# A change to a kernel

A Trainium2 kernel in raw Bass. Each change is traced through the code before it is run; then its result is given, and at the end why.

## The inputs

The reference program's inputs, by name, type and shape:

~~~text
x: float32 [8, 128, 256]
ctx_2048: float32 [8, 128, 256]
L0_attn_Wq: float32 [2048, 256]
L0_attn_Wk: float32 [512, 256]
L0_attn_Wv: float32 [512, 256]
L0_attn_Wo: float32 [256, 2048]
L0_xattn_ssm_kernel: float32 [16, 256]
L0_xattn_D: float32 [16]
L0_ffn_W_gate: float32 [16, 256]
L0_ffn_W_qkv: float32 [768, 256]
~~~

## The kernel

This version passes the check below. Parts that the changes do not touch are left out, as marked.

~~~python
import concourse.bass as bass
from concourse import mybir
from contextlib import ExitStack
FP32 = mybir.dt.float32
BF16 = mybir.dt.bfloat16
FP32R = mybir.dt.float32r
ALU = mybir.AluOpType
ACT = mybir.ActivationFunctionType
AX = mybir.AxisListType
P = 128
NB = 8
D = 256
C = D // P
NG = 4
HG = 4
NH = NG * HG
NS = 2
BH = NB // NS
TOK = BH * P
UNITS = NG * NS
XH = 16
HD = 8
NPAIR = HD * (HD + 1) // 2
PAIR_AT = [sum(HD - e for e in range(d)) for d in range(HD)]
FH = 16
FD = 16
FB = P // FD
FC = 4
CW = FC * FD
YW = 32
GROUP = 32
EPS = 1e-5
CONV = 4
COLS = ["K", "Q0", "Q1", "Q2", "Q3", "V"]
FRONT = ["K", "Q0", "Q1", "Q2", "Q3", "V", "C0"]
BODY = ["K", "Q0", "Q1", "Q2", "Q3", "C1", "C2", "C3", "C0", "V"]
LAST = ["C1", "C2", "C3"]
ROPED = ["K", "Q0", "Q1", "Q2", "Q3"]
def decoder_kernel(nc, xt_d, x_d, wqkv_d, wo_d, toep_d, dcoef_d, ctx_d, wf_d, cos_d, sin_d, ident_d,
                   anti_d, causal_d, ties_d, out_d):
    ctx = ExitStack()
    with ctx:
        def sb(name, shape, dt=FP32):
            return ctx.enter_context(nc.sbuf_tensor(name, shape, dt))
        def sem(name):
            return ctx.enter_context(nc.semaphore(name))
# ... lines 47 to 63 left out
        ident = sb("ident", [P, P])
# ... lines 65 to 75 left out
        t_sin = sb("t_sin", [P, 2, TOK])
# ... lines 77 to 81 left out
        probT = sb("probT", [P, 2, HG * P])
# ... lines 83 to 94 left out
        prod = q_rope[:, :, :, :].rearrange("p n h t -> p n (h t)").rearrange(
            "p n (a j i) -> p n a j i", j=HD, i=HD)
        kblock = w_raw[:, :, D:2 * D]
        wf = sb("wf", [P, C, 3 * D + FH])
        qmix = rot[:, :, 0:D]
        mixT = t_cos[:, :, 0:D]
        x2T = k_rope[:, :, 0:D]
        qf = w_raw[:, :, 0:D].rearrange("p j (n t) -> p j n t", t=P)
        gate = sb("gate", [P, FH])
        gexp = sb("gexp", [P, FH])
        gneg = sb("gneg", [P, 1])
        gsum = sb("gsum", [P, 1])
        gprob = sb("gprob", [P, 1])
        gscore = sb("gscore", [P, FH])
        gbest = sb("gbest", [P, 1])
        chosen = sb("chosen", [P, FH])
        kv_masked = x_raw[:, 0, :].rearrange("p (n d h) -> p n d h", n=2, h=FH)
        kv_shared = sb("kv_shared", [P, 2, FD])
        krep = sb("krep", [P, 2 * (P + FD)])
        vext = sb("vext", [P, NB, YW])
        yT = vT[:, :]
        yden = sb("yden", [P, FH])
        ynorm = [own.rearrange("p (h d) -> p h d", d=FD) for own in (x_raw[:, 1, 0:D], x_raw[:, 1, D:2 * D])]
        bank = [ctx.enter_context(nc.psum_tensor(f"bank{i}", [P, 512], FP32)) for i in range(8)]
        proj_bank = [bank[0], bank[1]]
        score_bank = [bank[2], bank[3]]
        probT_bank, headT_bank = bank[4], bank[5]
        acc_bank = [bank[6], bank[7]]
        front_bank = dict(zip(FRONT, [bank[0], bank[1], bank[6], bank[7], bank[4], bank[0], bank[1]]))
        fscore_bank = [bank[4], bank[5], bank[3]]
        fprobT_bank = bank[2]
        mix_bank, tf_bank, kvf_bank, y_bank = bank[0], bank[1], bank[6], bank[7]
        in_xt = sem("in_xt")
        x_hi_done = sem("x_hi_done")
        x_lo_done = sem("x_lo_done")
        w_hi_done = sem("w_hi_done")
        w_lo_done = sem("w_lo_done")
        wo_hi_done = sem("wo_hi_done")
        wo_lo_done = sem("wo_lo_done")
        in_w_first = sem("in_w_first")
        in_w = sem("in_w")
        in_wo = sem("in_wo")
        in_trig = sem("in_trig")
        in_ident = sem("in_ident")
        in_toep = [sem("in_toep0"), sem("in_toep1")]
        in_skip = sem("in_skip")
        in_ctx = sem("in_ctx")
        in_x = sem("in_x")
        in_ffn = sem("in_ffn")
        mask_done = sem("mask_done")
        const_set = sem("const_set")
        toep_done = sem("toep_done")
        proj_done = sem("proj_done")
        rot_done = sem("rot_done")
# ... lines 149 to 170 left out
        ln3 = [sem(f"ln3_{n}") for n in ("sum", "stats", "aggr", "eps", "rstd", "out")]
# ... lines 172 to 183 left out
        qf_done = sem("qf_done")
        gneg_done = sem("gneg_done")
        gexp_done = sem("gexp_done")
        gprob_done = sem("gprob_done")
        gscore_done = sem("gscore_done")
        gbest_done = sem("gbest_done")
        chosen_done = sem("chosen_done")
        masked_done = sem("masked_done")
        shared_done = sem("shared_done")
        krep_done = sem("krep_done")
        vext_done = sem("vext_done")
        ksT_done = sem("ksT_done")
        kblock_done = sem("kblock_done")
        fscores_done = sem("fscores_done")
        fmax_done = sem("fmax_done")
        fexp_done = sem("fexp_done")
        fpt_done = sem("fpt_done")
        fptcopy_done = sem("fptcopy_done")
        yT_done = sem("yT_done")
        yT_copied = sem("yT_copied")
        y_done = sem("y_done")
        yden_done = sem("yden_done")
        ynorm_done = sem("ynorm_done")
        stored = sem("stored")
        def proj_count(u, i):
            return len(FRONT) + len(BODY) * u + i + 1
        def item_bank(i):
            return proj_bank[(len(FRONT) + i) % 2]
        def rope_count(u_next, name):
            return len(ROPED) * u_next + ROPED.index(name) + 1
        def rope_parity(j_next, name):
            return (len(ROPED) * j_next + ROPED.index(name)) % 2
        def two_back(eng, done, n, k):
            if k >= 2:
                eng.wait_ge(done, 4 * n + k - 1)
        def at_least(eng, done, n, back):
            if not (isinstance(n, int) and n < back):
                eng.wait_ge(done, n - back + 1)
        block = ctx.enter_context(nc.Block())
        def phase_a(eng, unit):
            for v in range(NG - 1):
                unit(v, 0, True, True)
                unit(v, 1, True, True)
            unit(NG - 1, 0, True, False)
            unit(NG - 1, 1, False, False)
        NEAR, FAR = range(0, HD // 2), range(HD // 2, HD)
        CLOSE, NEXT, LEFT, WIDE = range(0, 2), range(2, 3), range(3, 6), range(6, HD)
        def pair_products(eng, b, j, distances):
            q = qmix[:, j, :].rearrange("p (a i) -> p a i", i=HD)
            pr = prod[:, j, :, :, :].rearrange("p a j i -> p a (j i)")
            y = y36[:, b, :, :, :].rearrange("p c h n -> p (c h) n")
            for d in distances:
                at, n = PAIR_AT[d], HD - d
                last = eng.tensor_tensor(pr[:, :, d * HD:d * HD + (n - 1) * (HD + 1) + 1:HD + 1],
                                         y[:, :, at:at + n], q[:, :, 0:n], ALU.mult)
                if d:
                    last = eng.tensor_tensor(pr[:, :, d:d + (n - 1) * (HD + 1) + 1:HD + 1],
                                             y[:, :, at:at + n], q[:, :, d:HD], ALU.mult)
            return last
        @block.sync
        def _(sp):
            def load_toep(u, j):
                if not (isinstance(u, int) and u <= 1):
                    sp.wait_ge(proj_done, proj_count(u - 2, BODY.index("C3")))
                sp.dma_start(toep[:, j, :, :], toep_d[:, bass.ds(2 * u, 2), :]).then_inc(in_toep[j], 16)
            sp.dma_start(x_raw[:, :, :], xt_d[:, 0, :, :]).then_inc(in_xt, 16)
            sp.dma_start(cos[:, :], cos_d).then_inc(in_trig, 16)
            sp.dma_start(sin[:, :], sin_d).then_inc(in_trig, 16)
            sp.dma_start(ctxT[:, :, :, :], ctx_d).then_inc(in_ctx, 16)
            load_toep(0, 0)
            sp.dma_start(dcoef[:, :], dcoef_d).then_inc(in_skip, 16)
            sp.dma_start(anti[:, :], anti_d).then_inc(in_skip, 16)
            sp.dma_start(ident[:, :], ident_d).then_inc(in_ident, 16)
            sp.wait_ge(x_lo_done, 1)
            sp.dma_start(x_raw[:, :, :], xt_d[:, 1, :, :]).then_inc(in_xt, 16)
            sp.dma_start(wo_raw[:, :, :], wo_d[:, 0:HG, :]).then_inc(in_wo, 16)
            load_toep(1, 1)
            sp.dma_start(x[:, :, :], x_d).then_inc(in_x, 16)
            for v in range(NG - 1):
                sp.wait_ge(w_lo_done, 2 * v + 2)
                sp.dma_start(w_raw[:, :, :], wqkv_d[:, v + 1, :, :]).then_inc(in_w, 16)
                sp.wait_ge(wo_lo_done, v + 1)
                sp.dma_start(wo_raw[:, :, :], wo_d[:, bass.ds(HG * v + HG, HG), :]).then_inc(in_wo, 16)
                load_toep(2 * v + 2, 0)
                load_toep(2 * v + 3, 1)
            sp.dma_start(wf[:, :, :], wf_d).then_inc(in_ffn, 16)
            sp.dma_start(causal_raw[:, :], causal_d).then_inc(in_ffn, 16)
            sp.dma_start(ties[:, :], ties_d).then_inc(in_ffn, 16)
            for b in range(NB):
                sp.wait_ge(ln3[5], b + 1)
                sp.dma_start(out_d[b, :, :], x[:, b, :]).then_inc(stored, 16)
            sp.wait_ge(stored, 16 * NB)
        @block.tensor
        def _(pe):
            def project(j, name, out, first=False):
                col = COLS.index(name) * P
                for n, (wp, xp) in enumerate(((w_hi, x_hi), (w_hi, x_lo), (w_lo, x_hi))):
                    if first and n == 1:
                        pe.wait_ge(x_lo_done, 1)
                    if first and n == 2:
                        pe.wait_ge(w_lo_done, 1)
                    for c in range(C):
                        last = pe.matmul(out[:, :], wp[:, c, col:col + P], xp[:, j, c, :],
                                         start=(c + n == 0), stop=(c == C - 1 and n == 2))
                last.then_inc(proj_done, 1)
            def v_turn(u_next, out):
                pe.wait_ge(vT_done, u_next + 1)
                for b in range(BH):
                    last = pe.transpose(out[:, b * P:(b + 1) * P], vT[:, b * P:(b + 1) * P], ident[:, :])
                last.then_inc(v_turned, 1)
            def conv(j, i, bank_out):
                hh, lb = i // 2, i % 2
                out = bank_out[:, 0:NB * NPAIR]
                for m in range(lb + 1):
                    tap = (lb - m) * P
                    last = pe.matmul(out, toep[:, j, hh, tap:tap + P],
                                     kv[:, j, m, hh * NB:(hh + 1) * NB, :],
                                     start=(m == 0), stop=(m == lb))
                last.then_inc(proj_done, 1)
            def scores(u, j, k):
                if k == 0:
                    pe.wait_ge(rope_done, len(ROPED) * (u + 1))
                if isinstance(u, int) and 4 * u + k < 2:
                    pass
                else:
                    pe.wait_ge(exp_done, 4 * u + k - 1)
                for h in range(HG):
                    last = pe.matmul(score_bank[k % 2][:, h * P:(h + 1) * P],
                                     q_rope[:, j, h, k * P:(k + 1) * P],
                                     k_rope[:, j, k * P:(k + 1) * P], start=True, stop=True)
                last.then_inc(scores_done, 1)
# ... lines 315 to 343 left out
            def unit(v, j, has_next, has_more):
                u = 2 * v + j
                items = BODY if has_next else LAST
                def item(name):
# ... lines 348 to 357 left out
                    else:
                        if name == "K" and j == 0:
                            pe.wait_ge(x_lo_done, 2)
                        if name in ("K", "Q2") and j == 1:
                            pe.wait_ge(w_lo_done, 2 * v + (3 if name == "K" else 4))
                        project(1 - j, name, item_bank(i))
                def turn(k):
                    t = 4 * u + k
                    pe.wait_ge(norm_done, t + 1)
                    if k:
                        pe.wait_ge(ptcopy_done, t)
                    for h in range(HG):
                        last = pe.transpose(probT_bank[:, h * P:(h + 1) * P],
                                            prob[:, k % 2, h * P:(h + 1) * P], ident[:, :])
                    last.then_inc(pt_done, 1)
                def values(k):
                    t = 4 * u + k
                    if k == 0:
                        pe.wait_ge(v_done, u + 1)
                    pe.wait_ge(ptcopy_done, t + 1)
                    if k:
                        pe.wait_ge(head_lo_done, t)
                    pe.matmul(headT_bank[:, :], v_tok[:, j, k * P:(k + 1) * P], probT[:, k % 2, :],
                              start=True, stop=True).then_inc(pv_done, 1)
                def output(k):
                    t = 4 * u + k
# ... lines 384 to 453 left out
            def x1_turn(b, j):
                pe.wait_ge(ln1[4], b + 1)
                if b in (1, 2):
                    pe.wait_ge(qmix_done, b)
                elif b:
                    pe.wait_ge(x2copy_done, max(1, b - 2))
                for c in range(C):
                    last = pe.transpose(mix_bank[:, c * P:(c + 1) * P], x[:, b, c * P:(c + 1) * P],
                                        ident[:, :])
                last.then_inc(x1T_done, 1)
            def mix_turn(b, j):
                pe.wait_ge(mixT_done, b + 1)
                pe.wait_ge(qmix_done, min(b + 3, NB))
                for c in range(C):
                    last = pe.transpose(mix_bank[:, c * P:(c + 1) * P], mixT[:, j, c * P:(c + 1) * P],
                                        ident[:, :])
                last.then_inc(mix_done, 1)
            def x2_turn(b, j):
                pe.wait_ge(ln2[5], b + 1)
                for c in range(C):
                    last = pe.transpose(mix_bank[:, c * P:(c + 1) * P], x[:, b, c * P:(c + 1) * P],
                                        ident[:, :])
                last.then_inc(x2T_done, 1)
            def gate_project(b, j):
                pe.wait_ge(x2copy_done, b + 1)
                at_least(pe, kblock_done, b, 1)
                for c in range(C):
                    last = pe.matmul(tf_bank[:, D:D + FH], x2T[:, j, c * P:(c + 1) * P],
                                     wf[:, c, 3 * D:3 * D + FH], start=(c == 0), stop=(c == C - 1))
                last.then_inc(gate_mm_done, 1)
            def kv_project(b, j, c):
                if c == 0:
                    at_least(pe, masked_done, b, 1)
                    at_least(pe, ynorm_done, b, 3)
                last = pe.matmul(kvf_bank[:, :], x2T[:, j, c * P:(c + 1) * P], wf[:, c, D:3 * D],
                                 start=(c == 0), stop=(c == C - 1))
                if c == C - 1:
                    last.then_inc(kvf_done, 1)
            def query_project(b, j):
                pe.wait_ge(gate_done, b + 1)
                for n in range(C):
                    for c in range(C):
                        last = pe.matmul(tf_bank[:, n * P:(n + 1) * P], wf[:, c, n * P:(n + 1) * P],
                                         x2T[:, j, c * P:(c + 1) * P], start=(c == 0), stop=(c == C - 1))
                last.then_inc(qT_done, 1)
            def key_turn(b):
                pe.wait_ge(krep_done, b + 1)
                pe.wait_ge(qf_done, b + 1)
                for e in range(2):
                    last = pe.transpose(tf_bank[:, e * P:(e + 1) * P], krep[:, e * P:(e + 1) * P], ident[:, :])
                last.then_inc(ksT_done, 1)
            def fscores(b, j, pair):
                if pair == 0:
                    pe.wait_ge(kblock_done, b + 1)
                if 4 * b + 2 * pair > 1:
                    pe.wait_ge(fexp_done, 4 * b + 2 * pair - 1)
                both = (2 * pair, 2 * pair + 1)
                bank_of = [fscore_bank[(4 * b + c) % 3] for c in range(FC)]
                for c in both:
                    pe.matmul(bank_of[c][:, :].rearrange("p (h k) -> p h k", k=P), identb[:, :],
                              causal[:, :].unsqueeze(1).to_broadcast([P, 4, P]), start=True, stop=False)
                for n in range(C):
                    for c in both:
                        rows = slice(c * GROUP, (c + 1) * GROUP)
                        last = pe.matmul(bank_of[c][:, n * D:(n + 1) * D], qf[rows, j, n, :],
                                         kblock[rows, j, :], start=False, stop=(n == C - 1),
                                         tile_position=(c * GROUP, 0))
                        if n == C - 1:
                            last.then_inc(fscores_done, 1)
            def fturn(b, c):
                pe.wait_ge(fexp_done, 4 * b + c + 1)
                at_least(pe, fptcopy_done, 4 * b + c, 1)
                for h in range(4):
                    last = pe.transpose(fprobT_bank[:, h * P:(h + 1) * P],
                                        prob[:, c % 2, h * P:(h + 1) * P], ident[:, :])
                last.then_inc(fpt_done, 1)
            def fvalues(b, c):
                pe.wait_ge(fptcopy_done, 4 * b + c + 1)
                if c == 0:
                    pe.wait_ge(vext_done, b + 1)
                    at_least(pe, yT_copied, b, 1)
                for h in range(4):
                    last = pe.matmul(y_bank[h * YW:(h + 1) * YW, c * P:(c + 1) * P], vext[:, b, :],
                                     probT[:, c % 2, h * P:(h + 1) * P], start=True, stop=True,
                                     tile_position=(0, h * YW))
                if c == FC - 1:
                    last.then_inc(yT_done, 1)
            def y_turn(b):
                pe.wait_ge(yT_copied, b + 1)
                pe.wait_ge(masked_done, min(b + 3, NB))
                at_least(pe, ynorm_done, b, 1)
                for c in range(FC):
                    last = pe.transpose(kvf_bank[:, c * P:(c + 1) * P], yT[:, c * P:(c + 1) * P],
                                        ident[:, :])
                last.then_inc(y_done, 1)
            phase_a(pe, unit)
            key_turn(0)
            pe.wait_ge(mask_done, 1)
            fscores(0, 0, 0)
            x2_turn(1, 1)
            gate_project(1, 1)
            kv_project(1, 1, 0)
            fscores(0, 0, 1)
            pe.wait_ge(acc_done, 2 * UNITS)
            def seq(i):
                if 0 <= i < NB:
                    fturn(i, 0)
                if i == 0:
                    x1_turn(4, 0)
                if 1 <= i + 1 < NB:
                    kv_project(i + 1, (i + 1) % 2, 1)
                    query_project(i + 1, (i + 1) % 2)
                if 0 <= i - 1 < NB:
                    fvalues(i - 1, 3)
                if 2 <= i + 2 < NB:
                    mix_turn(i + 2, i % 2)
                if 0 <= i < NB:
                    fturn(i, 1)
                if 1 <= i + 1 < NB:
                    key_turn(i + 1)
                if 0 <= i < NB:
                    fvalues(i, 0)
                if 0 <= i - 1 < NB:
                    y_turn(i - 1)
                if 1 <= i + 1 < NB:
                    fscores(i + 1, (i + 1) % 2, 0)
                if 2 <= i + 2 < NB:
                    x2_turn(i + 2, i % 2)
                if 0 <= i < NB:
                    fturn(i, 2)
                    fvalues(i, 1)
                if 2 <= i + 2 < NB:
                    gate_project(i + 2, i % 2)
                if 5 <= i + 5 < NB:
                    x1_turn(i + 5, (i + 1) % 2)
                if 2 <= i + 2 < NB:
                    kv_project(i + 2, i % 2, 0)
                if 0 <= i < NB:
                    fturn(i, 3)
                    fvalues(i, 2)
                if 1 <= i + 1 < NB:
                    fscores(i + 1, (i + 1) % 2, 1)
            for i in range(NB + 1):
                seq(i)
        @block.scalar
        def _(act):
            act.dma_start(w_raw[:, :, 0:3 * P], wqkv_d[:, 0, :, 0:3 * P]).then_inc(in_w_first, 16)
            act.dma_start(w_raw[:, :, 3 * P:], wqkv_d[:, 0, :, 3 * P:]).then_inc(in_w, 16)
            def split_w(g, part, uses):
                if g == 0 and part == 0:
                    act.wait_ge(in_w_first, 16)
                elif g == 0 or part == 0:
                    act.wait_ge(in_w, 16 * g + 16)
                if uses is not None:
                    act.wait_ge(proj_done, uses)
                cols = slice(part * 3 * P, (part + 1) * 3 * P)
                act.copy(w_hi[:, :, cols], w_raw[:, :, cols]).then_inc(w_hi_done, 1)
            def split_wo(g):
                act.wait_ge(in_wo, 16 * g + 16)
                act.copy(wo_hi[:, bass.ds(HG * g, HG), :], wo_raw[:, :, :]).then_inc(wo_hi_done, 1)
            act.wait_ge(in_xt, 16)
            act.copy(x_hi[:, 0, :, :], x_raw[:, :, :]).then_inc(x_hi_done, 1)
            split_w(0, 0, None)
            split_w(0, 1, None)
            def rotate(u_next, j_next, name, bank_in, count):
                r, par = rope_count(u_next, name), rope_parity(j_next, name)
                act.wait_ge(proj_done, count)
                if not (isinstance(r, int) and r <= 2):
                    act.wait_ge(sin_done, r - 2)
                H2 = P // 2
                act.copy(rot[0:H2, par, :], bank_in[H2:P, :])
                act.copy(rot[H2:P, par, :], bank_in[0:H2, :]).then_inc(rot_done, 1)
            def copy_vT(bank_in, count):
                act.wait_ge(proj_done, count)
                act.copy(vT[:, :], bank_in[:, :]).then_inc(vT_done, 1)
            def copy_v(u_next, j_next, bank_in):
                act.wait_ge(v_turned, u_next + 1)
                act.copy(v_tok[:, j_next, :], bank_in[:, :]).then_inc(v_done, 1)
            def conv_copy(j, i, h, bank_in, count):
                act.wait_ge(proj_done, count)
                act.copy(y36[:, :, i % 2, h, :],
                         bank_in[:, 0:NB * NPAIR].rearrange("p (b n) -> p b n", b=NB)
                         ).then_inc(conv_done, 1)
            def last_prob_copy():
                t = 4 * UNITS - 1
                act.wait_ge(pt_done, t + 1)
                act.wait_ge(pv_done, t - 1)
                act.copy(probT[:, 1, :], probT_bank[:, :]).then_inc(ptcopy_done, 1)
            def exps(u, k):
                t = 4 * u + k
                act.wait_ge(max_done, t + 1)
                if not (isinstance(t, int) and t < 2):
                    act.wait_ge(pt_done, t - 1)
                for h in range(HG):
                    last = act.activation(prob[:, k % 2, h * P:(h + 1) * P],
                                          score_bank[k % 2][:, h * P:(h + 1) * P], ACT.Exp,
                                          bias=neg_max[:, k % 2, h:h + 1],
                                          accum_out=den[:, k % 2, h:h + 1])
                last.then_inc(exp_done, 1)
            for n, name in enumerate(ROPED):
                rotate(0, 0, name, front_bank[name], n + 1)
            act.wait_ge(in_xt, 32)
            act.copy(x_hi[:, 1, :, :], x_raw[:, :, :]).then_inc(x_hi_done, 1)
            copy_vT(front_bank["V"], FRONT.index("V") + 1)
            copy_v(0, 0, front_bank["V"])
# ... lines 659 to 662 left out
            def unit(v, j, has_next, has_more):
# ... lines 664 to 678 left out
                def head_copy(k):
                    t = 4 * u + k
                    act.wait_ge(pv_done, t + 1)
                    two_back(act, wo_done, u, k)
                    act.copy(head_hi[:, k % 2, :], headT_bank[:, :]).then_inc(head_hi_done, 1)
                if not has_next:
                    item("C1")
# ... lines 686 to 724 left out
            def mix_query(b, j):
                act.wait_ge(x1T_done, b + 1)
                at_least(act, prod_done, b, 2)
                act.copy(qmix[:, j, :], mix_bank[:, 0:D]).then_inc(qmix_done, 1)
            def x2_copy(b, j):
                act.wait_ge(x2T_done, b + 1)
                act.copy(x2T[:, j, :], mix_bank[:, 0:D]).then_inc(x2copy_done, 1)
            def gate_copy(b):
                act.wait_ge(gate_mm_done, b + 1)
                at_least(act, chosen_done, b, 1)
                act.mul(gate[:, :], tf_bank[:, D:D + FH], -1.0).then_inc(gate_done, 1)
            def query_copy(b, j):
                act.wait_ge(qT_done, b + 1)
                act.mul(w_raw[:, j, 0:D], tf_bank[:, 0:D], FD ** -0.5).then_inc(qf_done, 1)
            def gate_exp(b):
                act.wait_ge(gneg_done, b + 1)
                at_least(act, gprob_done, b, 1)
                act.activation(gexp[:, :], gate[:, :], ACT.Exp, bias=gneg[:, 0:1], scale=-1.0,
                               accum_out=gsum[:, 0:1]).then_inc(gexp_done, 1)
            def key_copy(b, j):
                act.wait_ge(ksT_done, b + 1)
                act.copy(kblock[:, j, :], tf_bank[:, 0:D]).then_inc(kblock_done, 1)
            def values_in(b):
                act.wait_ge(shared_done, b + 1)
                act.wait_ge(gprob_done, b + 1)
                act.wait_ge(const_set, 1)
                act.activation(vext[:, b, 0:FD], kv_shared[:, 1, :], ACT.Copy,
                               scale=gprob[:, 0:1]).then_inc(vext_done, 1)
            def fexps(b, c):
                act.wait_ge(fmax_done, 4 * b + c + 1)
                at_least(act, fpt_done, 4 * b + c, 2)
                scored = fscore_bank[(4 * b + c) % 3]
                for h in range(4):
                    last = act.activation(prob[:, c % 2, h * P:(h + 1) * P], scored[:, h * P:(h + 1) * P],
                                          ACT.Exp, bias=fneg_max[:, c, h:h + 1])
                last.then_inc(fexp_done, 1)
            def fprob_copy(b, c):
                act.wait_ge(fpt_done, 4 * b + c + 1)
                act.copy(probT[:, c % 2, :], fprobT_bank[:, :]).then_inc(fptcopy_done, 1)
            def yT_copy(b):
                act.wait_ge(yT_done, b + 1)
                at_least(act, y_done, b, 1)
                act.copy(yT, y_bank[:, :]).then_inc(yT_copied, 1)
            phase_a(act, unit)
            x2_copy(0, 0)
            gate_copy(0)
            gate_exp(0)
            mix_query(3, 1)
            query_copy(0, 0)
            values_in(0)
            key_copy(0, 0)
            x2_copy(1, 1)
            fexps(0, 0)
            def seq(i):
                if 2 <= i + 1 < NB:
                    x2_copy(i + 1, (i + 1) % 2)
                if 0 <= i - 1 < NB:
                    fprob_copy(i - 1, 2)
                if 1 <= i < NB:
                    fexps(i, 0)
                if 5 <= i + 4 < NB:
                    mix_query(i + 4, i % 2)
                if 1 <= i + 1 < NB:
                    gate_copy(i + 1)
                if 0 <= i - 1 < NB:
                    fprob_copy(i - 1, 3)
                if 0 <= i < NB:
                    fexps(i, 1)
                if 1 <= i + 1 < NB:
                    gate_exp(i + 1)
                if 0 <= i < NB:
                    fprob_copy(i, 0)
                if i == 0:
                    mix_query(4, 0)
                if 0 <= i < NB:
                    fexps(i, 2)
                if 1 <= i + 1 < NB:
                    query_copy(i + 1, (i + 1) % 2)
                if 0 <= i - 1 < NB:
                    yT_copy(i - 1)
                if 1 <= i + 1 < NB:
                    values_in(i + 1)
                    key_copy(i + 1, (i + 1) % 2)
                if 0 <= i < NB:
                    fprob_copy(i, 1)
                    fexps(i, 3)
            for i in range(NB + 1):
                seq(i)
        @block.vector
        def _(dve):
            def take_cos(u_next, j_next, name, bank_in):
                r, par = rope_count(u_next, name), rope_parity(j_next, name)
                dve.wait_ge(rot_done, r)
                if not (isinstance(r, int) and r <= 2):
                    dve.wait_ge(rope_done, r - 2)
                dve.tensor_tensor(t_cos[:, par, :].rearrange("p (b t) -> p b t", b=BH),
                                  bank_in[:, :].rearrange("p (b t) -> p b t", b=BH),
                                  cos[:, :].unsqueeze(1).to_broadcast([P, BH, P]),
                                  ALU.mult).then_inc(cos_done, 1)
            def add_sin(u_next, j_next, name):
                r, par = rope_count(u_next, name), rope_parity(j_next, name)
                if name == "K":
                    dst = k_rope[:, j_next % 2, :]
                else:
                    dst = q_rope[:, j_next % 2, int(name[1]), :]
                dve.wait_ge(cos_done, r)
                dve.wait_ge(sin_done, r)
                dve.tensor_tensor(dst, t_cos[:, par, :], t_sin[:, par, :], ALU.add
                                  ).then_inc(rope_done, 1)
            dve.memset(half_pow[:, :], -0.5)
            dve.memset(krep[:, :], 0.0)
            dve.memset(vext[:, :, FD + 1:YW], 0.0)
            dve.memset(vext[:, :, FD:FD + 1], 1.0).then_inc(const_set, 1)
            def split_lo(lo, raw, hi, hi_ready, count, done):
                dve.wait_ge(hi_ready, count)
                dve.tensor_tensor(lo, raw, hi.bitcast(FP32), ALU.subtract).then_inc(done, 1)
            def split_w(g, part):
                cols = slice(part * 3 * P, (part + 1) * 3 * P)
                split_lo(w_lo[:, :, cols], w_raw[:, :, cols], w_hi[:, :, cols], w_hi_done,
                         2 * g + part + 1, w_lo_done)
            def add_skip(u, j):
                dve.wait_ge(in_toep[j], 8 * (u - j) + 16)
                for hh in range(2):
                    last = dve.scalar_tensor_tensor(toep[:, j, hh, 0:P], anti[:, :],
                                                    dcoef[:, bass.ds(2 * u + hh, 1)],
                                                    toep[:, j, hh, 0:P], ALU.mult, ALU.add)
                last.then_inc(toep_done, 1)
# ... lines 852 to 862 left out
            def row_max(u, k):
                t = 4 * u + k
                dve.wait_ge(scores_done, t + 1)
                dve.tensor_reduce(neg_max[:, k % 2, :],
                                  score_bank[k % 2][:, :].rearrange("p (h k) -> p h k", h=HG),
                                  axis=AX.X, op=ALU.max, negate=True).then_inc(max_done, 1)
            def invert(u, k):
                t = 4 * u + k
                dve.wait_ge(exp_done, t + 1)
                dve.reciprocal(rden[:, k % 2, :], den[:, k % 2, :]).then_inc(rden_done, 1)
            split_lo(x_lo[:, 1, :, :], x_raw[:, :, :], x_hi[:, 1, :, :], x_hi_done, 2, x_lo_done)
            row_max(0, 0)
# ... lines 875 to 877 left out
            def accumulate(u, j, a):
                dve.wait_ge(wo_done, 4 * u + 2 * a + 2)
                if a == 0:
                    dve.wait_ge(in_x, 16)
                own = x[:, j * BH + 2 * a:j * BH + 2 * a + 2, :]
                dve.tensor_tensor(own, acc_bank[a][:, :].rearrange("p (b n) -> p b n", b=2), own,
                                  ALU.add).then_inc(acc_done, 1)
            def unit(v, j, has_next, has_more):
                u = 2 * v + j
                def cos_item(name):
                    take_cos(u + 1, j + 1, name, item_bank(BODY.index(name)))
                def add_item(name):
                    add_sin(u + 1, j + 1, name)
                def prob_copy(k):
                    t = 4 * u + k
                    dve.wait_ge(pt_done, t + 1)
                    two_back(dve, pv_done, u, k)
                    dve.tensor_copy(probT[:, k % 2, :], probT_bank[:, :]).then_inc(ptcopy_done, 1)
                def head_low(k):
                    t = 4 * u + k
                    dve.wait_ge(head_hi_done, t + 1)
                    dve.tensor_tensor(head_lo[:, k % 2, :], headT_bank[:, :],
                                      head_hi[:, k % 2, :].bitcast(FP32), ALU.subtract
                                      ).then_inc(head_lo_done, 1)
                if not has_next:
# ... lines 903 to 931 left out
                    dve.tensor_copy(causal[:, :], causal_raw[:, :])
                    dve.tensor_copy(identb[:, :], ident[:, :]).then_inc(mask_done, 1)
                    gating(0)
                    return
# ... lines 936 to 968 left out
            def first_stats(s):
# ... lines 970 to 978 left out
                dve.tensor_scalar(var_eps1[:, s * BH:(s + 1) * BH], mean_var1[:, s * BH:(s + 1) * BH, 1],
                                  EPS, None, ALU.add).then_inc(ln1[2], 1)
            def first_apply(b, j):
                dve.wait_ge(ln1[3], b // BH + 1 if isinstance(b, int) else NS)
                dve.tensor_scalar(x[:, b, :], x[:, b, :], mean_var1[:, b, 0:1], rstd1[:, bass.ds(b, 1)],
                                  ALU.subtract, ALU.mult).then_inc(ln1[4], 1)
            def norm_stats(n, ln, b, src):
                dve.wait_ge(ln[0], b + 1)
                dve.bn_stats(stats_of[n][:, :], src).then_inc(ln[1], 1)
            def norm_aggr(n, ln, b):
                dve.wait_ge(ln[1], b + 1)
                dve.memset(carrier[:, n:n + 1], 0.0)
                dve.bn_aggr(mean_var_of[n][:, :], stats_of[n][:, :]).then_inc(ln[2], 1)
            def norm_eps(n, ln, b):
                dve.wait_ge(ln[2], b + 1)
                dve.tensor_scalar(var_eps_of[n][:, :], mean_var_of[n][:, 1:2], EPS, None, ALU.add
                                  ).then_inc(ln[3], 1)
            def norm_apply(n, ln, b, src, out):
                dve.wait_ge(ln[4], b + 1)
                dve.tensor_scalar(out, src, mean_var_of[n][:, 0:1], rstd_of[n][:, 0:1],
                                  ALU.subtract, ALU.mult).then_inc(ln[5], 1)
            def second_apply(b, j):
                norm_apply(0, ln2, b, x[:, b, :], x[:, b, :])
            def mix_sum(b, j):
                dve.wait_ge(prod_done, b + 1)
                at_least(dve, mix_done, b, 2)
                dve.tensor_reduce(mixT[:, j, :], prod[:, j, :, :, :], axis=AX.X, op=ALU.add
                                  ).then_inc(mixT_done, 1)
            def add_mix(b, j):
                dve.wait_ge(mix_done, b + 1)
                dve.wait_ge(ln1[4], b + 1)
                dve.tensor_tensor(x[:, b, :], mix_bank[:, 0:D], x[:, b, :], ALU.add).then_inc(ln2[0], 1)
            def mix_norm(b, j):
                add_mix(b, j)
                norm_stats(0, ln2, b, x[:, b, :])
                norm_aggr(0, ln2, b)
                norm_eps(0, ln2, b)
                second_apply(b, j)
            def gating(b):
# ... lines 1018 to 1021 left out
                dve.scalar_tensor_tensor(gscore[:, :], gate[:, :], gneg[:, 0:1], ties[:, :],
                                         ALU.is_equal, ALU.mult).then_inc(gscore_done, 1)
                dve.wait_ge(gscore_done, b + 1)
                dve.tensor_reduce(gbest[:, 0:1], gscore[:, :], axis=AX.X, op=ALU.max
# ... lines 1026 to 1031 left out
            def share(b):
                dve.wait_ge(chosen_done, b + 1)
                dve.wait_ge(kvf_done, b + 1)
                dve.tensor_tensor(kv_masked[:, :, :, :],
                                  kvf_bank[:, :].rearrange("p (n d h) -> p n d h", n=2, h=FH),
                                  chosen[:, :].unsqueeze(1).unsqueeze(2).to_broadcast([P, 2, FD, FH]),
                                  ALU.mult).then_inc(masked_done, 1)
                dve.wait_ge(gexp_done, b + 1)
                at_least(dve, vext_done, b, 1)
                dve.reciprocal(gprob[:, 0:1], gsum[:, 0:1]).then_inc(gprob_done, 1)
                dve.wait_ge(masked_done, b + 1)
                dve.tensor_reduce(kv_shared[:, :, :], kv_masked[:, :, :, :], axis=AX.X, op=ALU.add).then_inc(shared_done, 1)
                dve.wait_ge(shared_done, b + 1)
                at_least(dve, ksT_done, b, 1)
                dve.tensor_copy(kz, kv_shared[:, 0, :].unsqueeze(1).unsqueeze(1).to_broadcast([P, 2, FC, FD])
                                ).then_inc(krep_done, 1)
            def frow_max(b, c):
                dve.wait_ge(fscores_done, 4 * b + c + 1)
                dve.tensor_reduce(fneg_max[:, c, :],
                                  fscore_bank[(4 * b + c) % 3][:, :].rearrange("p (h k) -> p h k", h=4),
                                  axis=AX.X, op=ALU.max, negate=True).then_inc(fmax_done, 1)
            y = kvf_bank[:, :].rearrange("p (h d) -> p h d", h=FH)
            def y_flat(b):
                return ynorm[b % 2][:, :, :].rearrange("p h d -> p (h d)")
            def y_invert(b):
                dve.wait_ge(y_done, b + 1)
                dve.reciprocal(yden[:, :], y[:, :, FD]).then_inc(yden_done, 1)
            def y_scale(b):
                dve.wait_ge(yden_done, b + 1)
                dve.tensor_tensor(ynorm[b % 2][:, :, :], y[:, :, 0:FD],
                                  yden[:, :].unsqueeze(2).to_broadcast([P, FH, FD]), ALU.mult
                                  ).then_inc(ynorm_done, 1)
# ... lines 1064 to 1074 left out
            def seq(i):
                if 0 <= i - 2 < NB:
                    y_invert(i - 2)
                    y_scale(i - 2)
                if i == 0:
                    first_stats(1)
                elif 2 <= i + 1 < NB:
                    second_apply(i + 1, (i + 1) % 2)
                if 0 <= i - 3 < NB:
                    norm_apply(1, ln3, i - 3, y_flat(i - 3), x[:, i - 3, :])
                if 1 <= i < NB:
                    frow_max(i, 0)
                    frow_max(i, 1)
                if i == 0:
                    gating(1)
                if 2 <= i + 2 < NB:
                    mix_sum(i + 2, i % 2)
                if i == 0:
                    first_apply(4, 0)
                elif 1 <= i + 1 < NB:
                    gating(i + 1)
                if 0 <= i < NB:
                    frow_max(i, 2)
                if 0 <= i - 2 < NB:
                    norm_stats(1, ln3, i - 2, y_flat(i - 2))
                    norm_aggr(1, ln3, i - 2)
                    norm_eps(1, ln3, i - 2)
                if 1 <= i + 1 < NB:
                    share(i + 1)
                if 2 <= i + 2 < NB:
                    add_mix(i + 2, i % 2)
                    norm_stats(0, ln2, i + 2, x[:, i + 2, :])
                    norm_aggr(0, ln2, i + 2)
                    norm_eps(0, ln2, i + 2)
                if 0 <= i < NB:
                    frow_max(i, 3)
                if 5 <= i + 5 < NB:
                    first_apply(i + 5, (i + 1) % 2)
            for i in range(NB + 3):
                seq(i)
        @block.gpsimd
        def _(pool):
            def pairs(u_next, head, buf, distances=range(HD)):
                if not (isinstance(u_next, int) and u_next <= 1):
                    pool.wait_ge(proj_done, proj_count(u_next - 2, BODY.index("C3")))
                src = ctxT[:, :, bass.ds(head * NB, 2 * NB), :]
                for d in distances:
                    at, n = PAIR_AT[d], HD - d
                    last = pool.tensor_tensor(kv[:, buf, :, :, at:at + n], src[:, :, :, 0:n],
                                              src[:, :, :, d:HD], ALU.mult)
                if distances[-1] == HD - 1:
                    last.then_inc(kv_done, 1)
            def times_sin(u_next, j_next, name):
                r, par = rope_count(u_next, name), rope_parity(j_next, name)
                pool.wait_ge(rot_done, r)
                if not (isinstance(r, int) and r <= 2):
                    pool.wait_ge(rope_done, r - 2)
                pool.tensor_tensor(t_sin[:, par, :].rearrange("p (b t) -> p b t", b=BH),
                                   rot[:, par, :].rearrange("p (b t) -> p b t", b=BH),
                                   sin[:, :].unsqueeze(1).to_broadcast([P, BH, P]), ALU.mult
                                   ).then_inc(sin_done, 1)
            pool.wait_ge(in_trig, 32)
# ... lines 1137 to 1140 left out
            def split_wo(g):
                pool.wait_ge(wo_hi_done, g + 1)
                heads = bass.ds(HG * g, HG)
                pool.tensor_tensor(wo_lo[:, heads, :], wo_raw[:, :, :], wo_hi[:, heads, :].bitcast(FP32),
                                   ALU.subtract).then_inc(wo_lo_done, 1)
            def normalize(u, k):
                pool.wait_ge(rden_done, 4 * u + k + 1)
                own = prob[:, k % 2, :].rearrange("p (h k) -> p h k", h=HG)
                pool.tensor_tensor(own, own, rden[:, k % 2, :].unsqueeze(2).to_broadcast([P, HG, P]),
                                   ALU.mult).then_inc(norm_done, 1)
            normalize(0, 0)
            split_wo(0)
# ... lines 1153 to 1155 left out
                def sin_item(name):
                    times_sin(u + 1, j + 1, name)
# ... lines 1158 to 1179 left out
            def second_power(b):
                power(rstd_of[0][:, :], var_eps_of[0][:, :], ln2, b + 1)
            def products(b, j, distances):
                if distances[0] == 0:
                    pool.wait_ge(qmix_done, b + 1)
                    at_least(pool, mixT_done, b, 2)
                last = pair_products(pool, b, j, distances)
                if distances[-1] == HD - 1:
                    last.then_inc(prod_done, 1)
            def add_ffn(b):
                pool.wait_ge(ynorm_done, b + 1)
                pool.wait_ge(ln2[5], b + 1)
                y_flat = ynorm[b % 2][:, :, :].rearrange("p h d -> p (h d)")
                pool.tensor_tensor(y_flat, y_flat, x[:, b, :], ALU.add).then_inc(ln3[0], 1)
            def power(dst, src, ln, count):
                pool.wait_ge(ln[-3], count)
                pool.tensor_tensor(dst, src, half_pow[:, 0:dst.shape[1]], ALU.pow).then_inc(ln[-2], 1)
            phase_a(pool, unit)
            products(1, 1, range(0, 4))
            second_power(0)
            products(1, 1, range(4, HD))
            products(2, 0, range(0, HD))
            second_power(1)
            products(3, 1, range(0, 3))
            power(rstd1[:, BH:NB], var_eps1[:, BH:NB], ln1, 2)
            products(3, 1, range(3, HD))
            products(4, 0, range(0, 5))
            second_power(2)
            products(4, 0, range(5, HD))
            second_power(3)
            def seq(i):
                if 0 <= i < NB:
                    add_ffn(i)
                if 5 <= i + 5 < NB:
                    products(i + 5, (i + 1) % 2, NEAR)
                    products(i + 5, (i + 1) % 2, FAR)
                if 0 <= i < NB:
                    power(rstd_of[1][:, :], var_eps_of[1][:, :], ln3, i + 1)
                if 4 <= i + 4 < NB:
                    second_power(i + 4)
            for i in range(NB + 1):
                seq(i)
def _layouts(a):
    import numpy as np
    f = np.float32
    x = np.asarray(a["x"]).reshape(NB * P, D)
    L = {}
    L["xt"] = x.T.reshape(C, P, NS, TOK).transpose(1, 2, 0, 3)
    L["x"] = x.reshape(NB, P, D).transpose(1, 0, 2)
    wq = np.asarray(a["L0_attn_Wq"]).reshape(NG, HG * P, D)
    wk = np.asarray(a["L0_attn_Wk"]).reshape(NG, P, D)
    wv = np.asarray(a["L0_attn_Wv"]).reshape(NG, P, D)
    w = np.concatenate([wk, wq, wv], axis=1)
# ... lines 1233 to 1240 left out
    qkv = np.asarray(a["L0_ffn_W_qkv"])
    shared = qkv[D:].reshape(2, FH, FD, D).transpose(0, 2, 1, 3).reshape(2 * D, D)
    query = qkv[:D].reshape(FC, 2, 2, FD, D).transpose(1, 0, 2, 3, 4).reshape(D, D)
    wf = np.concatenate([query, shared, np.asarray(a["L0_ffn_W_gate"])], axis=0)
    L["wf"] = wf.T.reshape(C, P, 3 * D + FH).transpose(1, 0, 2)
# ... lines 1246 to 1256 left out
def kernel(**inputs):
# ... lines 1258 to 1261 left out
    for name, a in _layouts(inputs).items():
        arrays[f"in_{name}"] = a
        args.append(nc.dram_tensor(f"in_{name}", a.shape, mybir.dt.from_np(a.dtype),
                                   kind="ExternalInput").ap())
    out = nc.dram_tensor("out", (NB, P, D), FP32, kind="ExternalOutput").ap()
# ... lines 1267 to 1270 left out
~~~

## The check

Each version is built for the chip and then run in the instruction-level simulator with its race detector on. The run must end, and the outputs must be finite and agree with the reference within bounds. A version can fail by a data race, a semaphore race, a deadlock, NaN or inf, wrong values, a read of memory that it has not written, or a refusal by the build. The simulator fills memory that was never written with NaN and refuses most reads of bytes that still belong to an earlier tile. The race detector takes semaphore waits and drains, with what follows from them, as order. Queue order serves between TensorE's matmuls and transposes, except in the row-tile case below; on another engine it does not order a compute instruction's write after an earlier compute instruction's read, whatever the distance. It also counts as data races, when nothing orders them, two engines on one PSUM bank and 32-partition quadrant, reads included; two matmuls from different row tiles of one tiling mode into one bank and quadrant; and two Pool instructions in which different Q7 cores both read or both write the same 16 partitions, the cores being counted from each operand's start partition. A wait on an engine's compute instruction covers its earlier compute instructions. Most reads of SBUF or PSUM bytes last written under another tensor's name are refused, padding included.

## Change 1, to the kernel above

~~~diff
--- before.py
+++ after.py
@@ -113,6 +113,8 @@
         krep = sb("krep", [P, 2 * (P + FD)])
         vext = sb("vext", [P, NB, YW])
         yT = vT[:, :]
+        last_yT = t_sin[:, 0, :]
+        last_yden = sb("last_yden", [P, FH])
         yden = sb("yden", [P, FH])
         ynorm = [own.rearrange("p (h d) -> p h d", d=FD) for own in (x_raw[:, 1, 0:D], x_raw[:, 1, D:2 * D])]
         bank = [ctx.enter_context(nc.psum_tensor(f"bank{i}", [P, 512], FP32)) for i in range(8)]
@@ -124,6 +126,12 @@
         fscore_bank = [bank[4], bank[5], bank[3]]
         fprobT_bank = bank[2]
         mix_bank, tf_bank, kvf_bank, y_bank = bank[0], bank[1], bank[6], bank[7]
+        LAST_B = NB - 1
+        PART = ((0, FC - 1), (FC - 1, FC))
+        last_yT_bank = [mix_bank, y_bank]
+        last_y_bank = [tf_bank, fprobT_bank]
+        def turn_bank(b, c):
+            return tf_bank if b == LAST_B and c % 2 else fprobT_bank
         in_xt = sem("in_xt")
         x_hi_done = sem("x_hi_done")
         x_lo_done = sem("x_lo_done")
@@ -202,6 +210,12 @@
         yT_done = sem("yT_done")
         yT_copied = sem("yT_copied")
         y_done = sem("y_done")
+        last_ptcopy_done = sem("last_ptcopy_done")
+        last_yT_done = sem("last_yT_done")
+        last_yT_copied = sem("last_yT_copied")
+        last_y_done = sem("last_y_done")
+        last_yden_done = sem("last_yden_done")
+        last_ynorm_done = sem("last_ynorm_done")
         yden_done = sem("yden_done")
         ynorm_done = sem("ynorm_done")
         stored = sem("stored")
@@ -522,9 +536,9 @@
                             last.then_inc(fscores_done, 1)
             def fturn(b, c):
                 pe.wait_ge(fexp_done, 4 * b + c + 1)
-                at_least(pe, fptcopy_done, 4 * b + c, 1)
+                at_least(pe, fptcopy_done, 4 * b + c, 2 if b == LAST_B and c else 1)
                 for h in range(4):
-                    last = pe.transpose(fprobT_bank[:, h * P:(h + 1) * P],
+                    last = pe.transpose(turn_bank(b, c)[:, h * P:(h + 1) * P],
                                         prob[:, c % 2, h * P:(h + 1) * P], ident[:, :])
                 last.then_inc(fpt_done, 1)
             def fvalues(b, c):
@@ -538,6 +552,30 @@
                                      tile_position=(0, h * YW))
                 if c == FC - 1:
                     last.then_inc(yT_done, 1)
+            def last_values(c):
+                if c < FC - 1:
+                    pe.wait_ge(fptcopy_done, 4 * LAST_B + c + 1)
+                else:
+                    pe.wait_ge(last_ptcopy_done, 1)
+                    pe.wait_ge(yT_copied, LAST_B)
+                if c == 0:
+                    pe.wait_ge(vext_done, NB)
+                for h in range(4):
+                    last = pe.matmul(last_yT_bank[c // (FC - 1)][h * YW:(h + 1) * YW, c * P:(c + 1) * P],
+                                     vext[:, LAST_B, :], probT[:, c % 2, h * P:(h + 1) * P],
+                                     start=True, stop=True, tile_position=(0, h * YW))
+                if c >= FC - 2:
+                    last.then_inc(last_yT_done, 1)
+            def last_y_turn(n):
+                pe.wait_ge(last_yT_copied, n + 1)
+                if n == 0:
+                    pe.wait_ge(last_ptcopy_done, 1)
+                else:
+                    pe.wait_ge(fptcopy_done, 4 * NB - 1)
+                for c in range(*PART[n]):
+                    last = pe.transpose(last_y_bank[n][:, c * P:(c + 1) * P],
+                                        last_yT[:, c * P:(c + 1) * P], ident[:, :])
+                last.then_inc(last_y_done, 1)
             def y_turn(b):
                 pe.wait_ge(yT_copied, b + 1)
                 pe.wait_ge(masked_done, min(b + 3, NB))
@@ -593,8 +631,20 @@
                     fvalues(i, 2)
                 if 1 <= i + 1 < NB:
                     fscores(i + 1, (i + 1) % 2, 1)
-            for i in range(NB + 1):
+            for i in range(LAST_B):
                 seq(i)
+            fturn(LAST_B, 0)
+            fvalues(LAST_B - 1, 3)
+            fturn(LAST_B, 1)
+            last_values(0)
+            fturn(LAST_B, 2)
+            last_values(1)
+            fturn(LAST_B, 3)
+            last_values(2)
+            y_turn(LAST_B - 1)
+            last_values(3)
+            last_y_turn(0)
+            last_y_turn(1)
         @block.scalar
         def _(act):
             act.dma_start(w_raw[:, :, 0:3 * P], wqkv_d[:, 0, :, 0:3 * P]).then_inc(in_w_first, 16)
@@ -760,11 +810,15 @@
                 last.then_inc(fexp_done, 1)
             def fprob_copy(b, c):
                 act.wait_ge(fpt_done, 4 * b + c + 1)
-                act.copy(probT[:, c % 2, :], fprobT_bank[:, :]).then_inc(fptcopy_done, 1)
+                act.copy(probT[:, c % 2, :], turn_bank(b, c)[:, :]).then_inc(fptcopy_done, 1)
             def yT_copy(b):
                 act.wait_ge(yT_done, b + 1)
                 at_least(act, y_done, b, 1)
                 act.copy(yT, y_bank[:, :]).then_inc(yT_copied, 1)
+            def last_yT_copy(n):
+                act.wait_ge(last_yT_done, n + 1)
+                cols = slice(PART[n][0] * P, PART[n][1] * P)
+                act.copy(last_yT[:, cols], last_yT_bank[n][:, cols]).then_inc(last_yT_copied, 1)
             phase_a(act, unit)
             x2_copy(0, 0)
             gate_copy(0)
@@ -808,8 +862,20 @@
                 if 0 <= i < NB:
                     fprob_copy(i, 1)
                     fexps(i, 3)
-            for i in range(NB + 1):
+            for i in range(LAST_B):
                 seq(i)
+            fprob_copy(LAST_B - 1, 2)
+            fexps(LAST_B, 0)
+            fprob_copy(LAST_B - 1, 3)
+            fexps(LAST_B, 1)
+            fprob_copy(LAST_B, 0)
+            fexps(LAST_B, 2)
+            fprob_copy(LAST_B, 1)
+            fexps(LAST_B, 3)
+            fprob_copy(LAST_B, 2)
+            yT_copy(LAST_B - 1)
+            last_yT_copy(0)
+            last_yT_copy(1)
         @block.vector
         def _(dve):
             def take_cos(u_next, j_next, name, bank_in):
@@ -1110,8 +1176,50 @@
                     frow_max(i, 3)
                 if 5 <= i + 5 < NB:
                     first_apply(i + 5, (i + 1) % 2)
-            for i in range(NB + 3):
+            for i in range(LAST_B):
                 seq(i)
+            def last_scale(n):
+                heads = slice(4 * PART[n][0], 4 * PART[n][1])
+                wide = heads.stop - heads.start
+                turned = last_y_bank[n][:, :].rearrange("p (h d) -> p h d", h=FH)[:, heads, :]
+                own = ynorm[LAST_B % 2][:, heads, :]
+                dve.wait_ge(last_y_done, n + 1)
+                dve.reciprocal(last_yden[:, heads], turned[:, :, FD]).then_inc(last_yden_done, 1)
+                dve.wait_ge(last_yden_done, n + 1)
+                dve.tensor_tensor(own, turned[:, :, 0:FD],
+                                  last_yden[:, heads].unsqueeze(2).to_broadcast([P, wide, FD]), ALU.mult
+                                  ).then_inc(last_ynorm_done, 1)
+                dve.wait_ge(last_ynorm_done, n + 1)
+                last = dve.tensor_tensor(own, own, x[:, LAST_B, :].rearrange("p (h d) -> p h d", d=FD)[:, heads, :],
+                                         ALU.add)
+                if n == 1:
+                    last.then_inc(ln3[0], 1)
+            def ffn_norm(b):
+                norm_stats(1, ln3, b, y_flat(b))
+                norm_aggr(1, ln3, b)
+                norm_eps(1, ln3, b)
+            def ffn_apply(b):
+                norm_apply(1, ln3, b, y_flat(b), x[:, b, :])
+            y_invert(LAST_B - 2)
+            y_scale(LAST_B - 2)
+            ffn_apply(LAST_B - 3)
+            frow_max(LAST_B, 0)
+            frow_max(LAST_B, 1)
+            ffn_norm(LAST_B - 2)
+            frow_max(LAST_B, 2)
+            frow_max(LAST_B, 3)
+            ffn_apply(LAST_B - 2)
+            dve.wait_ge(fpt_done, 4 * NB)
+            dve.tensor_copy(probT[:, (FC - 1) % 2, :], turn_bank(LAST_B, FC - 1)[:, :]
+                            ).then_inc(last_ptcopy_done, 1)
+            y_invert(LAST_B - 1)
+            y_scale(LAST_B - 1)
+            last_scale(0)
+            ffn_norm(LAST_B - 1)
+            last_scale(1)
+            ffn_apply(LAST_B - 1)
+            ffn_norm(LAST_B)
+            ffn_apply(LAST_B)
         @block.gpsimd
         def _(pool):
             def pairs(u_next, head, buf, distances=range(HD)):
@@ -1208,7 +1316,7 @@
             products(4, 0, range(5, HD))
             second_power(3)
             def seq(i):
-                if 0 <= i < NB:
+                if 0 <= i < LAST_B:
                     add_ffn(i)
                 if 5 <= i + 5 < NB:
                     products(i + 5, (i + 1) % 2, NEAR)
~~~

### Trace

1. Hunks, in order.
- New `last_yT = t_sin[:, 0, :]` ([128, 512] fp32) and `last_yden`.
- `LAST_B = 7`, `PART = ((0,3),(3,4))`, `last_yT_bank` = banks 0, 7; `last_y_bank` = banks 1, 2; `turn_bank(7,c)` = bank 1 for odd c, else bank 2.
- Six new semaphores.
- `fturn`: for b=7, c>0 the `fptcopy_done` wait goes two back; output to `turn_bank`.
- New PE `last_values`, `last_y_turn`; PE loop stops at i=6, then a written-out tail.
- ACT: `fprob_copy` reads `turn_bank`; new `last_yT_copy`; tail.
- DVE: `last_scale`, a copy into `probT[:, 1, :]`, tail.
- Pool: `add_ffn(7)` dropped.

2. Totals. `fpt_done` reaches 32 (four `fturn` per block). `fptcopy_done`: through i=6 ACT has copied up to (6,1), count 26; the tail adds (6,2), (6,3), (7,0), (7,1), (7,2), giving 31. `last_y_turn(1)` waits `4 * NB - 1` = 31, met. `yT_done`, `yT_copied`, `y_done`, `ynorm_done` end at 7, and `last_values(3)` waits `yT_copied` 7. `ln3[0]` gets 7 from Pool and 1 from `last_scale(1)`. `vext_done` is 8 after `values_in(7)` in i=6. DVE applies for b=0..3 in the loop and 4, 5, 6, 7 in the tail, so `ln3[5]` reaches 8. All targets are reachable.

3. Deadlock? PE `fturn(7,0)` needs `fexp_done` 29 and `fptcopy_done` 28: ACT (6,2), `fexps(7,0)`, (6,3); `frow_max(7,0)` needs `fscores(7,·,0)` from PE's i=6, and `ffn_apply(4)` before it needs Pool `power` 5, which needs only `ffn_norm(4)` from i=6. `fturn(7,1)` waits fexp 30, fptcopy 28. `fexps(7,2)` needs `frow_max(7,2)`, behind `ffn_norm(5)`, which needs `add_ffn(5)`; that follows `y_scale(5)` at the tail's start. `fturn(7,3)` waits fexp 32, fptcopy 30. The DVE copy waits `fpt_done` 32, and `last_values(3)` follows it. `yT_copy(6)` needs `yT_done` 7 from `fvalues(6,3)`, early. `y_invert(6)` needs `y_turn(6)`, which needs `yT_copy(6)` and `ynorm_done` 6. No cycle appears.

4. Bank 1 as transpose target. `fturn(7,1)` writes it; its last reader was `key_copy(7)`, and `fscores(7,·,0)` waited `kblock_done` 8 earlier on PE. `fturn(7,3)` waits `fptcopy_done` 31−2+1 = 30, which is copy (7,1), the reader of bank 1. Bank 2: `fturn(7,0)` waits 28 (copy (6,3)); `fturn(7,2)` waits 29 (copy (7,0)). Each write follows its bank's last read.

5. The DVE copy: `dve.wait_ge(fpt_done, 4 * NB)` then a write of `probT[:, 1, :]` from bank 1. The slot's last reader is `last_values(1)`, issued before `fturn(7,3)` on PE, so the wait on count 32 covers it. The last writer, ACT copy (7,1), is covered through `last_values(1)`'s wait on 30. ACT's concurrent copy (7,2) reads bank 2 and writes slot 0, disjoint. That ACT write waits `fpt_done` 31, and `last_values(0)`, reader of slot 0, precedes `fturn(7,2)`. Copy (7,0) waits 29; slot 0's reader `fvalues(6,2)` is in i=6. Copy (7,1) waits 30; `fvalues(6,3)` precedes `fturn(7,1)`.

6. Bank 0 under `last_values(0..2)`, index `c // 3` = 0. Earlier readers: `x2_copy(7)`, covered by `gate_project(7)` waiting `x2copy_done` 8; `add_mix(7)`, covered by `x2_turn(7)` waiting `ln2[5]` 8; `mix_query(7)`, covered by `mix_turn` waiting `qmix_done` 8. `last_yT_copy(0)` waits `last_yT_done` 1, raised at c=2, and reads columns 0:384, written on all 128 partitions (4 × `YW` = 128). `last_values(3)` writes bank 7, columns 384:512, after `yT_copied` 7, the read of bank 7 by `yT_copy(6)`. `last_yT_copy(1)` reads exactly those columns after count 2.

7. `last_yT`. ACT writes it under the name `t_sin` before PE reads it under the same name. Earlier users: Pool `times_sin` wrote, DVE `add_sin` read after `sin_done` and raised `rope_done`; PE's `scores` waits `rope_done` for every unit, and ACT's wait on `last_yT_done` inherits that. The call of `scores` lies in the left-out part of `unit`; DVE's later increments (`fmax_done`) also cover `add_sin`. No printed line uses `t_sin` after phase A. Shape 512 = `TOK`.

8. `last_y_turn(0)` writes bank 1 columns 0:384 after `last_ptcopy_done` 1, the DVE read of bank 1. `last_y_turn(1)` writes bank 2 columns 384:512 after fptcopy 31. `last_scale(0)` reads bank 1 viewed as h=16, d=32, heads 0:12 = columns 0:384; `last_scale(1)` reads bank 2 heads 12:16 = 384:512. PE's write of bank 2 can overlap DVE's read of bank 1 only, a different bank. Layout equals that of `y` in bank 6. One PSUM input per DVE instruction.

9. `last_scale` writes `ynorm[1]`. Its previous content, block 5, was read by `ffn_apply(5)` on DVE, and queue order does not order a write after that read. Is there a semaphore chain? `ffn_apply(5)` precedes the `probT` copy, which raises `last_ptcopy_done`; PE waits on it in `last_values(3)` and `last_y_turn(0)`; DVE waits `last_y_done`. A wait on a compute instruction covers that engine's earlier compute instructions, so the order holds. Pool's `add_ffn(5)` is covered through `ln3[0]`. `y_scale(6)` writes `ynorm[0]` after `ffn_apply(4)`: `fmax_done` 29, ACT, PE, `y_done` 7 closes that. The reads of `last_yden` and `own` wait on `last_yden_done` and `last_ynorm_done`. The n=0 add has no increment, but the n=1 add's `ln3[0]` covers it. `x[:, 7, :]` was written by `second_apply(7)` in i=6, followed by `fmax_done` increments that the same chain carries.

10. `ln3[0]` now has two incrementing engines. Pool's seventh increment comes from `add_ffn(6)`; DVE's comes in `last_scale(1)`, after `ffn_norm(6)` has waited `ln3[0]` ≥ 7. So the wait for 7 can only be met by Pool, since DVE's increment is issued after it, and the wait for 8 needs both. Counts are unambiguous.

11. Shared norm buffers. Order in the tail: apply(4), norm(5), apply(5), norm(6), apply(6), norm(7), apply(7). `norm_aggr(b)` overwrites `mean_var_of[1]`, read by apply(b−1); it waits `ln[1]` on `bn_stats(b)`, a later instruction, which covers the apply. `norm_eps(b)` overwrites `var_eps_of[1]`, read by Pool's power(b−1); apply(b−1) waited `ln[4]` first. Power(b) overwrites `rstd_of[1]` after waiting `ln[3]`, which covers apply(b−1). `bn_stats(7)` overwrites `stats_of[1]`, read by `bn_aggr(6)`: it waits `ln3[0]` 8, raised by a later DVE instruction. `bn_stats(6)` against `bn_aggr(5)`: `add_ffn(6)` waited `ynorm_done` 7, later than that read. `bn_stats(5)` against `bn_aggr(4)`: `ynorm_done` 6 likewise. The `carrier` memset in norm(b) follows the wait on `bn_stats(b)`.

12. `prob` and the rest. `fexps(7,c)` waits `fpt_done` two back: 27, 28, 29, 30 minus nothing, that is counts 27..30, covering the turns that read the slot: (7,2) needs (7,0) = 29, (7,3) needs (7,1) = 30. `y_turn(6)` keeps its waits (`masked_done` 8, `ynorm_done` 6). `yden` in `y_invert(6)` is ordered after `y_scale(5)` by `y_turn(6)`. Space grows by 64 bytes per partition; six semaphores stay under the 256 that the Trainium skill ("Trainium Kernel Development and Optimization") gives per core, of which some are reserved.

13. Forecast. No cycle, unordered access or unwritten read was found in the printed lines. The riskiest new access is the same-engine overwrite of `ynorm[1]` in `last_scale(0)`, closed by `pe.wait_ge(last_ptcopy_done, 1)` followed by `dve.wait_ge(last_y_done, n + 1)`. The version is expected to pass.

Verdict before the run: it passes the check (chance of passing: 85 in 100).

### Result

The version passed the check.

## Why change 1 passed

A near version failed with a data race:

~~~text
RaceCondition: Single-core race (core 0)
WRITE(var_eps3) without proper synchronization with prior op READ(var_eps3) which is Pool instruction #284, but this WRITE is only synchronized with Pool instructions through #283.
Prior Instruction I-4767 :  PL TensorTensor wait:S[ln3_eps]>=7 out=[dt.float32@rstd3_set:[[1, 128], [1, 1]]] in=[dt.float32@var_eps3_set:[[1, 128], [1, 1]], dt.float32@half_pow_set:[[4, 128], [1, 1]]] op=AluOpType.pow  update:S[ln3_rstd]++1
[cut]
~~~

From that version to this one:

~~~diff
--- before.py
+++ after.py
@@ -1218,6 +1218,6 @@
             ffn_norm(LAST_B - 1)
             last_scale(1)
+            ffn_apply(LAST_B - 1)
             ffn_norm(LAST_B)
-            ffn_apply(LAST_B - 1)
             ffn_apply(LAST_B)
         @block.gpsimd
~~~

All blocks' third norms share single buffers: `stats_of[1]`, `mean_var_of[1]`, `var_eps_of[1]`, `rstd_of[1]`. The written-out DVE tail therefore holds only if block 6's apply comes before block 7's norm, which the order `ffn_apply(LAST_B - 1)`, `ffn_norm(LAST_B)` gives. `norm_apply` opens with `dve.wait_ge(ln[4], b + 1)`, here `ln3_rstd` ≥ 7, raised by Pool's `power` for block 6. That wait puts Pool's read of the eps buffer before `norm_eps` for block 7 overwrites it.

The near version swaps the two calls. Its message names the reader: I-4767, a `pow` that waits `ln3_eps>=7`, reads `var_eps3` and raises `ln3_rstd`, which is block 6's `power`. The writer is cut from the message; the printed call `power(rstd_of[1][:, :], var_eps_of[1][:, :], ln3, i + 1)` shows that `var_eps3` is `var_eps_of[1]`, its only printed writer is `norm_eps`, and the write that follows block 6's is block 7's. Its waits on `ln3[0]`, `ln3[1]`, `ln3[2]` reach Pool only up to `add_ffn(6)`, the instruction before that `power`, which fits "#283" against "#284".

The rule: a compute instruction's write after another engine's compute read needs a semaphore chain from that read, or from a later compute instruction or a drain of the reader's engine. It comes from the message, and the Trainium skill ("Trainium Architecture — The Big Picture") says engines synchronize only through semaphores. The swap would also overwrite `mean_var_of[1]` before block 6's apply reads it (read from the code; the message shown does not report it).

On a chip. No chip run of this version is shown, and a pass in the simulator leaves that open.

The trace in hindsight. Step 11 decided it: "apply(b−1) waited `ln[4]` first" is the wait the near version loses. Step 13 ranked the `ynorm[1]` overwrite as riskiest; the near run points to the shared norm buffers.

Step 8 is false in "can overlap DVE's read of bank 1 only": `y_invert(6)` and `y_scale(6)` read bank 6, and `last_y_turn(1)` has no wait on `ynorm_done` 7, so those reads can overlap too. Bank 6 is not bank 2, so no conflict follows.

Step 7 rested on the left-out call of `scores` and on no unseen use of `t_sin`; step 12's semaphore margin rested on a total that left-out lines hide. The pass settles both for the build and the simulator.

To carry over. When a pipelined loop's last trips are written out by hand and blocks share single scratch buffers, list each buffer's writes and reads in the new order. Check that each overwrite follows a wait covering the previous block's last reader, especially one on another engine.
